# Timing of the head-output step in the software-pipelined cross-attention loop

A Trainium2 kernel in Tile, reviewed for correctness before it was run.

## The reference

~~~python
import numpy as np
import jax
import jax.numpy as jnp
def _softmax(x, axis=-1):
    return jax.nn.softmax(x, axis=axis)
def _gelu(x):
    return jax.nn.gelu(x, approximate=True)
def _silu(x):
    return jax.nn.silu(x)
def _sigmoid(x):
    return jax.nn.sigmoid(x)
def _layernorm(x, axis=-1, eps=1e-05):
    m = jnp.mean(x, axis=axis, keepdims=True)
    v = jnp.var(x, axis=axis, keepdims=True)
    return (x - m) / jnp.sqrt(v + eps)
def _scatter_add(tgt, idx, src, axis=0):
    return tgt.at[idx].add(src)
def _segment_sum(src, seg, n):
    return jax.ops.segment_sum(src, seg, n)
kernel_name = 'mk_decoder_preln_d1_seqx_r4_23ee3c'
def setup_inputs(seed: int=0):
    np.random.seed(seed)
    _w = jnp.asarray
    def _rec_inputs():
        import jax
        import jax.numpy as jnp
        _rk = jax.random.key(seed)
        x = 7.22e-05 + 1 * jax.random.normal(jax.random.fold_in(_rk, 1), (4, 512, 512), jnp.float32)
        _lenS = 512 - jax.random.randint(jax.random.fold_in(_rk, 7), (4,), 0, max(1, 512 // 4) + 1, jnp.int32)
        _lenS2 = 512 - jax.random.randint(jax.random.fold_in(_rk, 8), (4,), 0, max(1, 512 // 4) + 1, jnp.int32)
        _ctx_512P = jax.random.normal(jax.random.fold_in(_rk, 11), (4, 16, 128), jnp.float32)
        _ctx_512c = jax.random.dirichlet(jax.random.fold_in(_rk, 511), 0.3 * jnp.ones((16,), jnp.float32), (4, 512))
        _ctx_512t = jnp.einsum('bsk,bkd->bsd', _ctx_512c, _ctx_512P)
        _ctx_512t = _ctx_512t * jax.lax.rsqrt(jnp.mean(jnp.square(_ctx_512t)) + 1e-12) * 0.953939
        ctx_512 = -0.000514642 + 1.00011 * (_ctx_512t + 0.3 * jax.random.normal(jax.random.fold_in(_rk, 611), (4, 512, 128), jnp.float32))
        return (x, ctx_512)
    x, ctx_512 = _rec_inputs()
    def _L0_attn_setup():
        import jax, jax.numpy as jnp
        import numpy as np
        B, S, HID = (1, 1024, 512)
        NH, NKV, D = (16, 4, 128)
        QPG = NH // NKV
        GROUP = (QPG + 2) * D
        TOTAL = NKV * GROUP
        key = jax.random.key(seed)
        k0, k1, k2 = jax.random.split(key, 3)
        x = jax.random.normal(k0, (B, S, HID), dtype=jnp.float32)
        weight_qkv = jax.random.normal(k1, (TOTAL, HID), dtype=jnp.float32) * 0.02
        weight_proj = jax.random.normal(k2, (HID, NH * D), dtype=jnp.float32) * 0.02
        return {'x': x, 'weight_qkv': weight_qkv, 'weight_proj': weight_proj}
    _L0_attn_all = _L0_attn_setup()
    _L0_attn_in = {k: v for k, v in _L0_attn_all.items() if k in ('weight_qkv', 'weight_proj')}
    del _L0_attn_all
    def _L0_xattn_setup():
        import jax, jax.numpy as jnp
        import numpy as np
        import math
        NUM_Q_HEADS = 32
        NUM_KV_HEADS = 8
        key = jax.random.key(seed)
        k1, k2, k3 = jax.random.split(key, 3)
        B, S, E = (2, 512, 512)
        kv_E = NUM_KV_HEADS * (E // NUM_Q_HEADS)
        q = jax.random.normal(k1, (B, S, E), dtype=jnp.float32)
        k = jax.random.normal(k2, (B, S, kv_E), dtype=jnp.float32)
        v = jax.random.normal(k3, (B, S, kv_E), dtype=jnp.float32)
        return {'q': q, 'k': k, 'v': v}
    _L0_xattn_all = _L0_xattn_setup()
    _L0_xattn_in = {k: v for k, v in _L0_xattn_all.items() if k in ()}
    del _L0_xattn_all
    def _L0_ffn_setup():
        import jax, jax.numpy as jnp
        import numpy as np
        E = 8
        K = 2
        C = 512
        I = 352
        IS = I * 2
        B, T = (2, 512)
        key = jax.random.key(seed)
        ks = jax.random.split(key, 9)
        s = 0.02
        return {'x': jax.random.normal(ks[0], (B, T, C), dtype=jnp.float32), 'gate_w': jax.random.normal(ks[1], (E, C), dtype=jnp.float32) * s, 'w1': jax.random.normal(ks[2], (E, I, C), dtype=jnp.float32) * s, 'w2': jax.random.normal(ks[3], (E, I, C), dtype=jnp.float32) * s, 'w3': jax.random.normal(ks[4], (E, C, I), dtype=jnp.float32) * s, 'sw1': jax.random.normal(ks[5], (IS, C), dtype=jnp.float32) * s, 'sw2': jax.random.normal(ks[6], (IS, C), dtype=jnp.float32) * s, 'sw3': jax.random.normal(ks[7], (C, IS), dtype=jnp.float32) * s}
    _L0_ffn_all = _L0_ffn_setup()
    _L0_ffn_in = {k: v for k, v in _L0_ffn_all.items() if k in ('gate_w', 'w1', 'w2', 'w3', 'sw1', 'sw2', 'sw3')}
    del _L0_ffn_all
    return {'x': x, 'ctx_512': ctx_512, 'L0_attn_weight_qkv': _L0_attn_in['weight_qkv'], 'L0_attn_weight_proj': _L0_attn_in['weight_proj'], 'L0_ffn_gate_w': _L0_ffn_in['gate_w'], 'L0_ffn_w1': _L0_ffn_in['w1'], 'L0_ffn_w2': _L0_ffn_in['w2'], 'L0_ffn_w3': _L0_ffn_in['w3'], 'L0_ffn_sw1': _L0_ffn_in['sw1'], 'L0_ffn_sw2': _L0_ffn_in['sw2'], 'L0_ffn_sw3': _L0_ffn_in['sw3']}
def reference(x, ctx_512, L0_attn_weight_qkv, L0_attn_weight_proj, L0_ffn_gate_w, L0_ffn_w1, L0_ffn_w2, L0_ffn_w3, L0_ffn_sw1, L0_ffn_sw2, L0_ffn_sw3):
    import jax
    import jax.numpy as jnp
    def _L0_attn_ref(x, weight_qkv, weight_proj):
        import jax, jax.numpy as jnp
        import numpy as np
        B, S, HID = (1, 1024, 512)
        NH, NKV, D = (16, 4, 128)
        QPG = NH // NKV
        GROUP = (QPG + 2) * D
        TOTAL = NKV * GROUP
        b, s, _ = x.shape
        qkv = jnp.einsum('bsh,ph->bsp', x, weight_qkv).reshape(b, s, NKV, GROUP)
        q = qkv[..., :QPG * D].reshape(b, s, NKV, QPG, D)
        k = qkv[..., QPG * D:(QPG + 1) * D]
        v = qkv[..., (QPG + 1) * D:]
        scale = 1.0 / jnp.sqrt(jnp.float32(D))
        scores = jnp.einsum('bsgqd,btgd->bgqst', q, k) * scale
        causal = jnp.tril(jnp.ones((s, s), dtype=bool))
        scores = jnp.where(causal, scores, jnp.finfo(scores.dtype).min)
        attn = jax.nn.softmax(scores, axis=-1)
        out = jnp.einsum('bgqst,btgd->bsgqd', attn, v)
        out = out.reshape(b, s, NH * D)
        return jnp.einsum('bse,he->bsh', out, weight_proj)
    def _L0_xattn_ref(q, k, v):
        import jax, jax.numpy as jnp
        import numpy as np
        import math
        NUM_Q_HEADS = 32
        NUM_KV_HEADS = 8
        B, S, E = q.shape
        H, KV = (NUM_Q_HEADS, NUM_KV_HEADS)
        D = E // H
        G = H // KV
        scale = math.sqrt(D)
        qh = q.reshape(B, S, KV, G, D).transpose(0, 2, 3, 1, 4)
        kh = k.reshape(B, S, KV, D).transpose(0, 2, 1, 3)
        vh = v.reshape(B, S, KV, D).transpose(0, 2, 1, 3)
        scores = jnp.einsum('bkgsd,bktd->bkgst', qh, kh) / scale
        weights = jax.nn.softmax(scores, axis=-1)
        out = jnp.einsum('bkgst,bktd->bkgsd', weights, vh)
        return out.transpose(0, 3, 1, 2, 4).reshape(B, S, E)
    def _L0_ffn_ref(x, gate_w, w1, w2, w3, sw1, sw2, sw3):
        import jax, jax.numpy as jnp
        import numpy as np
        E = 8
        K = 2
        C = 512
        I = 352
        IS = I * 2
        B, T = (2, 512)
        Bq, Tq, Cq = x.shape
        xf = x.reshape(-1, Cq)
        logits = xf @ gate_w.T
        probs = jax.nn.softmax(logits.astype(jnp.float32), axis=-1)
        topk_p, topk_i = jax.lax.top_k(probs, K)
        comb = (jax.nn.one_hot(topk_i, E, dtype=jnp.float32) * topk_p[..., None]).sum(axis=1).astype(x.dtype)
        h1 = jnp.einsum('nc,eic->eni', xf, w1)
        h2 = jnp.einsum('nc,eic->eni', xf, w2)
        h = jax.nn.silu(h1) * h2
        eo = jnp.einsum('eni,eci->enc', h, w3)
        y = jnp.einsum('enc,ne->nc', eo, comb).reshape(Bq, Tq, Cq)
        sh = jax.nn.silu(xf @ sw1.T) * (xf @ sw2.T) @ sw3.T
        return y + sh.reshape(Bq, Tq, Cq)
    x = x + _L0_attn_ref(_layernorm(x, axis=-1), L0_attn_weight_qkv, L0_attn_weight_proj)
    x = x + _L0_xattn_ref(_layernorm(x, axis=-1), ctx_512, ctx_512)
    x = x + _L0_ffn_ref(_layernorm(x, axis=-1), L0_ffn_gate_w, L0_ffn_w1, L0_ffn_w2, L0_ffn_w3, L0_ffn_sw1, L0_ffn_sw2, L0_ffn_sw3)
    return x
_drawn_inputs = setup_inputs
def setup_inputs(seed=0):
    import zlib
    import numpy as np
    out = dict(_drawn_inputs(seed))
    spreads = {}
    factors = {'L0_ffn_gate_w': 7.285,
     'L0_ffn_w1': 6.287,
     'L0_ffn_w2': 6.159,
     'L0_ffn_w3': 6.161,
     'L0_ffn_sw1': 8.0,
     'L0_ffn_sw2': 8.0,
     'L0_ffn_sw3': 8.0}
    for name, (base, spread) in spreads.items():
        noise = np.random.default_rng([zlib.crc32(name.encode()), seed]).standard_normal(out[name].shape)
        drawn = base * np.exp(spread * noise) if base else spread * noise
        out[name] = jnp.asarray(drawn.astype(out[name].dtype))
    for name, factor in factors.items():
        out[name] = (out[name] * factor).astype(out[name].dtype)
    return out
~~~

## The kernel before

This version passed the check below.

Parts that the change does not touch are left out, as marked.

~~~python
from contextlib import ExitStack
import concourse.bass as bass
import concourse.tile as tile
from concourse import mybir
from concourse.masks import make_causal_mask, make_identity
from concourse._compat import with_exitstack
F32 = mybir.dt.float32
BF16 = mybir.dt.bfloat16
AF = mybir.ActivationFunctionType
ALU = mybir.AluOpType
AX = mybir.AxisListType
PSUM = bass.MemoryType.PSUM
P = 128
B, S, HID = 4, 512, 512
NT = S // P
NC = HID // P
NKV, QPG, D = 4, 4, 128
XKV, XG, XD = 8, 4, 16
E, I = 8, 352
IS = 2 * I
NI = -(-IS // P)
TT = B * NT
NTILE = (2 * B * S + E * (P - 1)) // P
I32 = mybir.dt.int32
IC = [(0, 128), (128, 128), (256, 96)]
EPS = 1e-5
MASK = -3.0e38
# ... lines 28 to 43 left out
):
    nc = tc.nc
    const = ctx.enter_context(tc.tile_pool(name="const", bufs=1))
    xpool = ctx.enter_context(tc.tile_pool(name="xpool", bufs=1))
    small = ctx.enter_context(tc.tile_pool(name="small", bufs=4))
    ident = const.tile([P, P], F32, tag="ident", name="ident")
    make_identity(nc, ident)
    maskf = const.tile([P, P], F32, tag="maskf", name="maskf")
    make_causal_mask(nc, maskf, mask_val=MASK)
    ones16 = const.tile([P, P], BF16, tag="ones16", name="ones16")
    nc.gpsimd.memset(ones16, 1.0)
    tri16 = const.tile([P, P], BF16, tag="tri16", name="tri16")
# ... lines 56 to 64 left out
    column = const.tile([P, P], F32, tag="column", name="column")
# ... lines 66 to 72 left out
    back = const.tile([P, TT], F32, tag="back", name="back")
# ... lines 74 to 80 left out
    rownum = const.tile([P, 1], F32, tag="rownum", name="rownum")
# ... lines 82 to 88 left out
    mults = const.tile([P, E, TT], F32, tag="mults", name="mults")
# ... lines 90 to 96 left out
    tileno = const.tile([P, NTILE, E], F32, tag="tileno", name="tileno")
# ... lines 98 to 104 left out
    mhalf = const.tile([P, NT], F32, tag="mhalf", name="mhalf")
    nc.gpsimd.memset(mhalf, -0.5)
    before = const.tile([P, E, E], F32, tag="before", name="before")
# ... lines 108 to 118 left out
    class Ordered:
        def __init__(self, engine):
            self.engine = engine
        def __getattr__(self, name):
            def call(*args, **kw):
                i = getattr(self.engine, name)(*args, **kw)
                if pinned or pinned_mm and self is tensor:
                    tc.keep_in_program_order(i)
                return i
# ... lines 128 to 131 left out
    xb = [xpool.tile([P, NT, HID], F32, tag=f"x{b}", name=f"x{b}") for b in range(B)]
    def norm_parts(b, dst, vector, gpsimd, engine):
        mv = small.tile([P, NT, 2], F32, tag="mv", name=f"mv{b}")
        def moments(s):
            st = small.tile([P, 6], F32, tag="st", name=f"st{b}_{s}")
            vector.bn_stats(st, xb[b][:, s, :])
            vector.bn_aggr(mv[:, s, :], st)
        def apply():
            rstd = small.tile([P, NT], F32, tag="rstd", name=f"rstd{b}")
            vector.tensor_scalar(rstd, mv[:, :, 1], EPS, None, ALU.add)
            gpsimd.tensor_tensor(rstd, rstd, mhalf, ALU.pow)
            for s in range(NT):
# ... lines 144 to 152 left out
    QSCALE = float(1.0 / D**0.5)
    OFF = [0, 128, 384, 768]
    fpool = ctx.enter_context(tc.tile_pool(name="ffn", bufs=1))
    dram = ctx.enter_context(tc.tile_pool(name="dram", bufs=1, space=bass.MemoryType.DRAM))
    normed = dram.tile([B * S + 1, HID], F32, tag="normed", name="normed")
    late_pj = ctx.enter_context(ExitStack())
    pj = late_pj.enter_context(tc.tile_pool(name="proj", bufs=1, side="right"))
    late_wp = ctx.enter_context(ExitStack())
    wp = late_wp.enter_context(tc.tile_pool(name="wattn", bufs=1))
    NB = 4
    cqTs, ckTs, vpad, ctxs = [], [], [], []
    cxn = cxnT = ctxT = rows0 = rows1 = None
    def heads(t):
        return t.rearrange("(h r) s -> h r s", r=32)
    def quarter(t, n):
        return t[:, n * P : (n + 1) * P]
    def five(tag, name, parts=(1,) * 5):
        t = wp.tile([P, 5 * S], F32, tag=tag, name=name)
# ... lines 171 to 201 left out
    with ExitStack() as ph:
        p2 = ph.enter_context(tc.tile_pool(name="a2", bufs=2))
        ps = ph.enter_context(tc.tile_pool(name="aps", bufs=2, space=PSUM))
# ... lines 205 to 207 left out
        wv = wp.tile([P, NC, NKV, D], F32, tag="wv", name="wv")
        wqk, wpr = [], []
        for g in range(NKV):
            t = wp.tile([P, NC, (QPG + 1) * D], F32, tag=f"wqk{g}", name=f"wqk{g}")
# ... lines 212 to 219 left out
            t = pj.tile([P, QPG, HID], F32, tag=f"wpr{g}", name=f"wpr{g}")
# ... lines 221 to 232 left out
        def norm(b):
            xns[b] = [
                p2.tile([P, HID], F32, tag="xn", name=f"xn{b}_{s}", bufs=4)
# ... lines 236 to 241 left out
        def norm_first():
            xns[0], parts = [], []
            def moments(s):
                st = small.tile([P, 6], F32, tag="st", name=f"fst{s}")
                mv = small.tile([P, 2], F32, tag="fmv", name=f"fmv{s}")
                rstd = small.tile([P, 1], F32, tag="frstd", name=f"frstd{s}")
                vector.bn_stats(st, xb[0][:, s, :])
                vector.bn_aggr(mv, st)
                vector.tensor_scalar(rstd, mv[:, 1:2], EPS, None, ALU.add)
                nc.gpsimd.tensor_tensor(rstd, rstd, mhalf[:, 0:1], ALU.pow)
                parts.append((mv, rstd))
            def apply(s):
                mv, rstd = parts[s]
                xn = p2.tile([P, HID], F32, tag="xn", name=f"xn0_{s}", bufs=4)
# ... lines 256 to 264 left out
        def turn(b, s):
            if s == 0:
                xnTs[b] = p2.tile([P, NC, S], F32, tag="xnT", name=f"xnT{b}", bufs=1)
            t = ps.tile([P, NC, P], F32, tag="t", name=f"xt{b}_{s}")
# ... lines 269 to 271 left out
        def product(name, operands, done):
            held = []
            def job(k, lhsT, rhs):
                if k == 0:
                    held.append(ps.tile([P, S], F32, tag="mm", name=name))
# ... lines 277 to 285 left out
        def values(b):
            jobs, vs[b] = [], {}
            for s in range(NT):
                def done(t, s=s):
                    v = p2.tile([P, NKV, D], F32, tag="v", name=f"v{b}_{s}", bufs=5)
# ... lines 291 to 304 left out
        def project(b, g, h):
            def done(t):
                if h == QPG:
                    kT = p2.tile([P, S], F32, tag="kT", name=f"kT{b}_{g}")
                    nc.scalar.copy(kT, t)
                    kTs[b, g] = kT
                else:
                    qT = p2.tile([P, S], F32, tag="qT", name=f"qT{b}_{g}_{h}", bufs=3)
# ... lines 313 to 332 left out
        def scores(u):
            b, g, h = u
            qT, kT = qTs.pop(u), kTs[b, g]
            pr = p2.tile([P, 10 * P], F32, tag="pr", name=f"pr{b}_{g}_{h}")
            nmx = small.tile([P, NT], F32, tag="nmx", name=f"nmx{b}_{g}_{h}")
            sm = small.tile([P, NT], F32, tag="sm", name=f"sm{b}_{g}_{h}")
            def part(i):
                n = (i + 1) * P
                sc = ps.tile([P, S], F32, tag="sc", name=f"sc{b}_{g}_{h}_{i}")
# ... lines 342 to 357 left out
            def divide():
                rs = small.tile([P, NT], F32, tag="rs", name=f"rs{b}_{g}_{h}")
                nc.vector.reciprocal(rs, sm)
                for j in range(NT):
                    w = pr[:, OFF[j] : OFF[j] + (j + 1) * P]
                    nc.vector.tensor_scalar(w, w, rs[:, j : j + 1], None, ALU.mult)
            return pr, [lambda i=i: part(i) for i in range(NT)], divide
        def attend(u, pr):
            b, g, h = u
            prT = p2.tile([P, NT, S], F32, tag="prT", name=f"prT{b}_{g}_{h}", bufs=1)
            def part(i):
                t = ps.tile([P, NC, P], F32, tag="t", name=f"tp{b}_{g}_{h}_{i}")
# ... lines 370 to 375 left out
            def last():
                po = ps.tile([P, S], F32, tag="po", name=f"po{b}_{g}_{h}")
# ... lines 378 to 385 left out
                o = pj.tile([P, S], F32, tag="oT", name=f"oT{b}_{g}_{h}", bufs=NKV * QPG)
# ... lines 387 to 395 left out
        for job in project(0, 0, QPG) + project(0, 0, 0):
            job()
        waiting, ahead, held = values(0), [], None
        first = norm_parts(0, lambda s: xns[B][s], nc.vector, nc.gpsimd, nc.vector)
        def enter_tile(s):
            t = ps.tile([P, S], F32, tag="t", name=f"tx0_{s}")
# ... lines 402 to 420 left out
        def claim_tokens():
            nonlocal cxnT
            cxnT = wp.tile([P, NC, S], F32, tag="wv", name="cxnT")
# ... lines 424 to 429 left out
        def norm_tokens():
            xns[B] = [
                p2.tile([P, HID], F32, tag="xn", name=f"cxn0_{s}", bufs=4)
# ... lines 433 to 451 left out
        for _ in range(2):
            waiting.pop(0)()
        for n, u in enumerate(units + [None]):
            between, turns = [lambda: None] * NT, []
            take = 4 if u is not None else len(waiting)
            vals = []
            if u is not None:
                b, g, h = u
                pr, between, divide = scores(u)
                if (b, g) == (0, 0):
                    take = (6, 8, 0, 0)[h]
                elif h == QPG - 1 and g < NKV - 1 and n > 12:
                    take = 0
                if b > 0 and (g, h) == (0, 0):
                    vals = values(b)
                    waiting[:0] = vals[:NC]
                    del vals[:NC]
                if b == B - 1 and g * QPG + h > 10:
                    turns = [(lambda s: lambda: enter_tile(s))(g * QPG + h - 12)]
                if (g, h) == (NKV - 1, 1) and b + 1 < B:
                    norm(b + 1)
                if h + 1 < QPG:
# ... lines 474 to 478 left out
            room = [1, 1, 1, 1, 1, 1, 0, 2] if held else [1, 1, 1, 1, 0, 0, 0, 0]
            total = min(take, len(waiting)) + len(ahead) + (8 if turns and b + 1 < B else 0)
            for k in (1, 2, 0, 3, 7, 5, 4) * 2:
                room[k] += sum(room) < total
            for k in (5, 4, 0, 3, 2, 1) * 2:
                room[k] -= sum(room) > total and room[k] > 0
            steps = attend(*held) if held else []
            for k in range(2 * NT):
                if k < NT:
                    between[k]()
                    if turns:
                        turns.pop(0)()
                        if not turns and b + 1 < B:
                            ahead = project(b + 1, 0, QPG) + project(b + 1, 0, 0)
                elif steps:
                    steps.pop(0)()
                for _ in range(room[k]):
                    late = k == NT - 1 and g == NKV - 1 and h == QPG - 1 and ahead
                    some = waiting if late and waiting else ahead or waiting
                    if some:
                        some.pop(0)()
# ... lines 500 to 502 left out
            for step in steps:
                step()
            if u is not None:
                divide()
                if b == B - 1:
# ... lines 508 to 511 left out
            if held:
                b_, g_, h_ = held[0]
                if h_ == QPG - 1 and (b_, g_) != (B - 1, NKV - 1):
                    waiting += output(b_, g_)
            for job in vals:
                job()
            held = (u, pr) if u is not None else None
        assert not waiting
        last_outs = [outs[B - 1, g] for g in range(NKV)]
    probs = fpool.tile([P, TT, E], F32, tag="probs", name="probs")
    ranks = fpool.tile([P, TT, E], F32, tag="ranks", name="ranks")
    gate = fpool.tile([P, NC, E], F32, tag="gate", name="gate")
    HALF = P // 2
    late_sh = ctx.enter_context(ExitStack())
    def open_shared():
        nonlocal sh, sw12, swl, sw3, hT
        sh = late_sh.enter_context(tc.tile_pool(name="shared", bufs=1, side="right"))
        sw12 = sh.tile([P, NC, 2, IS - HALF], F32, tag="sw12", name="sw12")
        swl = sh.tile([P, NC, 2, HALF], F32, tag="swl", name="swl")
        sw3 = sh.tile([P, NI, HID], F32, tag="sw3", name="sw3")
        hT = [sh.tile([P, S], F32, tag=f"hT{j}", name=f"shT{j}") for j in range(NI)]
# ... lines 533 to 540 left out
        return [lambda to=to, of=of: sync.dma_start(to, of) for to, of in moves]
    sh = sw12 = swl = sw3 = hT = None
    fnTs = {}
    def group(jobs, bank, name, operands, done):
# ... lines 545 to 562 left out
    def shared_jobs(b, bank):
        jobs = []
        fn = fnTs[b]
        for j in range(NI - 1):
            sl = []
            def gate_(t, j=j, sl=sl):
                sl.append(sh.tile([P, S], F32, tag="sl", name=f"sl{b}_{j}", bufs=2))
# ... lines 570 to 584 left out
        def both(t):
            sl = sh.tile([P, S], F32, tag="sl", name=f"sl{b}_l", bufs=2)
# ... lines 587 to 611 left out
    with ExitStack() as ph:
        p1 = ph.enter_context(tc.tile_pool(name="c1", bufs=1))
        p2 = ph.enter_context(tc.tile_pool(name="c2", bufs=2))
        ps = ph.enter_context(tc.tile_pool(name="cps", bufs=1, space=PSUM))
        NU = B * XKV
        xn, *more = five("wqk3", "cxn", (4, 1))
        xn = xn.rearrange("p (s d) -> p s d", s=NT)
        for b in range(2, B):
            more.append(p1.tile([P, S], F32, tag=f"ctx{b}", name=f"ctx{b}"))
# ... lines 621 to 623 left out
        def single(name):
            return ps.tile([P, S], F32, tag="s1", name=name, bufs=3)
# ... lines 626 to 634 left out
        def row_maxima(n, step, mm, tag="s1"):
            q, k = cqTs[n % NB], ckTs[n % NB]
            s, gp = divmod(step, 2)
            if step == 0:
                nmxs[n] = p2.tile([P, NT, XG], F32, tag="nmx", name=f"cnmx{n}")
            scs = [
                ps.tile([P, S], F32, tag=tag, name=f"s1_{n}_{step}_{i}", bufs=3)
# ... lines 642 to 661 left out
        def shift(n):
# ... lines 663 to 666 left out
            m = p2.tile([NT * XG, P], F32, tag="m", name=f"cm{n}")
# ... lines 668 to 673 left out
        def weights(n, step, mm, tag="s2"):
            q, k = cqTs[n % NB], ckTs[n % NB]
            t, gp = step // 2, 1 - step % 2
            scs = [
                ps.tile([P, S], F32, tag=tag, name=f"s2_{n}_{step}_{i}", bufs=3)
                for i in range(2)
            ]
            ws = [
                p2.tile([P, S], F32, tag="w", name=f"w{n}_{step}_{i}", bufs=10)
# ... lines 683 to 705 left out
                    rhs=ws[h],
                    start=t == 0,
                    stop=t == NT - 1,
                )
        def take(n, po):
            oT = p2.tile([P, S], F32, tag="oT", name=f"coT{n}")
            scalar.copy(oT, po)
            return oT
        def add_heads(n, oT):
            b, kv = divmod(n, XKV)
            t = single(f"to{n}")
            for s in range(NT):
                tensor.transpose(quarter(t, s), oT[:, s * P : (s + 1) * P], ident)
            t = t.rearrange("p (s g d) -> p s g d", s=NT, d=32)
            rs = p2.tile([P, NT, XG], F32, tag="rs", name=f"crs{n}")
            vector.reciprocal(rs, t[:, :, :, XD])
            o = p2.tile([P, NT, XG, XD], F32, tag="o", name=f"co{n}")
            vector.tensor_tensor(
                o,
                t[:, :, :, 0:XD],
                rs.unsqueeze(3).to_broadcast([P, NT, XG, XD]),
                ALU.mult,
            )
            xs = xb[b][:, :, kv * 64 : (kv + 1) * 64]
            gpsimd.tensor_tensor(xs, xs, o.rearrange("p s g d -> p s (g d)"), ALU.add)
        def route(b):
            parts = norm_parts(
                b, lambda s: xn[:, s, :], vector, gpsimd, vector if b == B - 1 else gpsimd
            )
            def tokens(s):
                if s == 0:
                    fnTs[b] = sh.tile([P, NC, S], F32, tag="fnT", name=f"fnT{b}")
                t = single(f"tf{b}_{s}")
                for c in range(NC):
                    tensor.transpose(quarter(t, c), xn[:, s, c * P : (c + 1) * P], ident)
                scalar.copy(
                    fnTs[b][:, :, s * P : (s + 1) * P],
                    t.rearrange("p (c d) -> p c d", c=NC),
                )
                if s == NT - 1:
                    sync.dma_start(
                        normed[b * S : (b + 1) * S].rearrange("(s p) d -> p s d", p=P), xn
                    )
            return parts, [lambda s=s: tokens(s) for s in range(NT)]
        def logits(b, bank, then):
            held = []
            def part(s):
                if s == 0:
                    t = bank(f"lg{b}")[:, 0 : NT * E]
                    held.append(t.rearrange("p (s e) -> p s e", e=E))
                for c in range(NC):
                    tensor.matmul(
                        held[0][:, s, :],
                        lhsT=fnTs[b][:, c, s * P : (s + 1) * P],
                        rhs=gate[:, c, :],
                        start=c == 0,
                        stop=c == NC - 1,
                    )
                if s == NT - 1:
                    then(held[0])
            return [lambda s=s: part(s) for s in range(NT)]
        def choose(b, lg):
            full = [P, NT, E, E]
            mx = small.tile([P, NT], F32, tag="gmx", name=f"gmx{b}")
            pb = small.tile([P, NT, E], F32, tag="pb", name=f"pb{b}")
            gt = small.tile(full, F32, tag="gt", name=f"gt{b}", bufs=1)
            ge = small.tile(full, F32, tag="ge", name=f"ge{b}", bufs=1)
            mine = pb.unsqueeze(3).to_broadcast(full)
            theirs = pb.unsqueeze(2).to_broadcast(full)
            these = slice(b * NT, (b + 1) * NT)
            def exp():
                vector.tensor_reduce(mx, lg, AX.X, ALU.max)
                vector.tensor_tensor(
                    pb, lg, mx.unsqueeze(2).to_broadcast([P, NT, E]), ALU.subtract
                )
                scalar.activation(pb, pb, AF.Exp)
            def divide():
                vector.tensor_reduce(mx, pb, AX.X, ALU.add)
                vector.reciprocal(mx, mx)
                vector.tensor_tensor(
                    pb, pb, mx.unsqueeze(2).to_broadcast([P, NT, E]), ALU.mult
                )
                vector.tensor_copy(probs[:, these, :], pb)
            def compare():
                vector.tensor_tensor(gt, theirs, mine, ALU.is_gt)
                vector.tensor_tensor(ge, theirs, mine, ALU.is_ge)
            def count():
                vector.tensor_tensor(
                    ge, ge, before.unsqueeze(1).to_broadcast(full), ALU.mult
                )
                vector.tensor_tensor(gt, gt, ge, ALU.max)
                vector.tensor_reduce(ranks[:, these, :], gt, AX.X, ALU.add)
            exp()
            return [divide, compare, count]
        LAG = 14
        SWAP = 8 * XKV + 16
        spare = ["fill", "s2", "s2", "s2"]
        def bank(name):
            tag = "fill" if busy else spare[0]
            spare.append(spare.pop(0))
            return ps.tile([P, S], F32, tag=tag, name=name, bufs=3 if tag == "s2" else 1)
        jobs, fill, po, last, oT = [], [], None, None, None
        for s in range(NT):
            group(
                fill,
                bank,
                f"pl{s}",
                [
                    (last_outs[g][h][:, s * P : (s + 1) * P], wpr[g][:, h, :])
                    for g in range(0 if s > 0 else NKV - 1, NKV)
                    for h in range(QPG)
                ],
                add_to(B - 1, s),
            )
        def run(some, count):
            for job in some[:count]:
                if job is not None:
                    job()
            del some[:count]
        busy = True
        moments, turn = [], []
        pinned = True
        def finish(pair):
            gather(*pair)
            return (pair[0], take(*pair[:2])) if pair[3] == NT - 1 else None
        for i in range(0, LAG, 2):
            n, step = divmod(i, 8)
            mm = []
            after = [row_maxima(n, step + k, mm, f"s{k + 1}") for k in range(2)]
            run(mm, 4)
            run(after, 2)
            run(fill, 2)
            if n > 0 and step == 0:
                shift(n - 1)
            if step == 2:
                prepare(n + 1)
        for i in range(LAG, NU * 8):
            n, step = divmod(i, 8)
            m, mstep = divmod(i - LAG, 8)
            whole = step % 2 == 0
            if i == SWAP:
                run(fill, len(fill))
                late_pj.close()
                loads = open_shared()
            mm1, mm2 = [], []
            ws, exps = weights(m, mstep, mm2)
            reduce = row_maxima(n, step, mm1)
            for j in range(2):
                mm2[j]()
                mm1[j]()
            exps()
            reduce()
            if whole:
                run(fill, -(-2 * len(fill) // (SWAP - i)) if i < SWAP else 2)
            elif last is not None:
                oT = finish(last)
            if step == 0:
                shift(n - 1)
            if n < NU - 1 and step == 3:
                prepare(n + 1)
            b, u = divmod(n, XKV)
            if b < B - 1:
                if u == XKV - 3 and step == 0:
                    moments, turn = enter(b + 1)
                if u >= XKV - 3 and moments:
                    run(moments, 1)
                if whole and (u == XKV - 2 and step > 3 or u == XKV - 1):
                    run(turn, 1 if u == XKV - 2 or step == 0 else 2)
            if mstep == 0:
                nextpo = ps.tile([P, S], F32, tag="po", name=f"cpo{m}")
            if whole:
                held = ws
            else:
                po = nextpo
                last = (m, po, ws + held, mstep // 2)
            if oT is not None and mstep == 2:
                add_heads(*oT)
                if oT[0] % XKV == XKV - 1:
                    b = oT[0] // XKV
                    parts, tokens = route(b)
                    jobs += parts + [None] * (4 if b > 0 else 2)
                    for job in tokens:
                        jobs += [(job,)] + [None] * (b > 0)
                    def more(b=b):
                        fill.extend(logits(b, bank, lambda lg: jobs.extend(choose(b, lg))))
                        fill.extend(shared_jobs(b, bank))
                    jobs.append(more)
                oT = None
            if jobs and not isinstance(jobs[0], tuple):
                run(jobs, 1)
            elif jobs and whole:
                jobs.pop(0)[0]()
            if i > SWAP:
                run(loads, 1)
        for i in range(NU * 8 - LAG, NU * 8, 2):
            m, mstep = divmod(i, 8)
            mm = []
            ws, exps = zip(*[weights(m, mstep + k, mm, f"s{2 - k}") for k in range(2)])
            run(mm, 4)
            run(list(exps), 2)
            run(fill, 2)
            if i == NU * 8 - LAG:
                shift(NU - 1)
            oT = finish(last) or oT
            if mstep == 0:
                po = ps.tile([P, S], F32, tag="po", name=f"cpo{m}")
            last = (m, po, ws[1] + ws[0], mstep // 2)
            if mstep == 2:
                add_heads(*oT)
                oT = None
            run(jobs, 2)
        run(fill, 4)
        oT = finish(last)
        busy = False
        run(fill, 4)
        add_heads(*oT)
        run(jobs, len(jobs))
        parts, tokens = route(B - 1)
        run(parts, len(parts))
        run(fill, len(fill) - 10)
        chosen = []
        parts = logits(B - 1, single, lambda lg: chosen.extend(choose(B - 1, lg)))
        for s in range(NT):
            tokens[s]()
            run(fill, 1)
            if s > 0:
                parts[s - 1]()
        run(fill, 1)
        parts[NT - 1]()
        run(chosen, len(chosen))
        run(fill, len(fill))
        pinned = pinned_mm = False
    late_wp.close()
    wall = ctx.enter_context(tc.tile_pool(name="wall", bufs=1))
    w1all = wall.tile([P, E, NC, I], F32, tag="w1all", name="w1all")
    w2all = wall.tile([P, E, NC, I], F32, tag="w2all", name="w2all")
    slots, gains = [], []
    with ExitStack() as ph:
        ps = ph.enter_context(tc.tile_pool(name="dps", bufs=1, space=PSUM))
        pd = ph.enter_context(ExitStack())
        p2 = pd.enter_context(tc.tile_pool(name="d2", bufs=1))
        sel = p2.tile([P, TT, E], BF16, tag="sel", name="sel")
        nc.vector.tensor_scalar(sel, ranks, 1.5, None, ALU.is_lt)
        pos = ps.tile([P, TT, E], F32, tag="pos", name="pos")
        nc.tensor.matmul(pos, lhsT=tri16, rhs=sel, start=True, stop=False)
        for d in range(1, TT):
            nc.tensor.matmul(
                pos[:, d:, :],
                lhsT=ones16,
                rhs=sel[:, : TT - d, :],
                start=False,
                stop=d == TT - 1,
            )
        tot = ps.tile([P, E], F32, tag="tot", name="tot")
        for d in range(TT):
            nc.tensor.matmul(
                tot, lhsT=ones16, rhs=sel[:, d, :], start=d == 0, stop=d == TT - 1
            )
        full = p2.tile([P, E, TT], F32, tag="full", name="full")
        nc.vector.tensor_tensor(
            full, tot.unsqueeze(2).to_broadcast([P, E, TT]), mults, ALU.is_gt
        )
        ntile = p2.tile([P, E], F32, tag="ntile", name="ntile")
        nc.vector.tensor_reduce(ntile, full, AX.X, ALU.add)
        ahead = p2.tile([P, E, E], F32, tag="ahead", name="ahead")
        nc.vector.tensor_tensor(
            ahead, before, ntile.unsqueeze(1).to_broadcast([P, E, E]), ALU.mult
        )
        first = p2.tile([P, E], F32, tag="first", name="first")
        nc.vector.tensor_reduce(first, ahead, AX.X, ALU.add)
        end = p2.tile([P, E], F32, tag="end", name="end")
        nc.vector.tensor_tensor(end, first, ntile, ALU.add)
        past = p2.tile([P, NTILE, E], F32, tag="past", name="past")
        nc.vector.tensor_tensor(
            past, tileno, end.unsqueeze(1).to_broadcast([P, NTILE, E]), ALU.is_ge
        )
        whose = p2.tile([P, NTILE], F32, tag="whose", name="whose")
        nc.vector.tensor_reduce(whose, past, AX.X, ALU.add)
        owner = fpool.tile([P, NTILE], I32, tag="owner", name="owner")
        nc.vector.tensor_scalar(owner, whose, float(E - 1), None, ALU.min)
        nc.vector.tensor_scalar(first, first, float(P), None, ALU.mult)
        slot = p2.tile([P, TT, E], F32, tag="slot", name="slot")
        nc.vector.tensor_tensor(
            slot, pos, first.unsqueeze(1).to_broadcast([P, TT, E]), ALU.add
        )
        for k in range(2):
            mine = p2.tile([P, TT, E], F32, tag="mine", name=f"mine{k}")
            nc.vector.scalar_tensor_tensor(
                mine, ranks, float(k), slot, ALU.is_equal, ALU.mult
            )
            at = p2.tile([P, TT], F32, tag="at", name=f"at{k}")
            nc.vector.tensor_reduce(at, mine, AX.X, ALU.add)
            t = fpool.tile([P, TT], I32, tag=f"slots{k}", name=f"slots{k}")
            nc.vector.tensor_copy(t, at)
            slots.append(t)
            nc.vector.scalar_tensor_tensor(
                mine, ranks, float(k), probs, ALU.is_equal, ALU.mult
            )
            t = fpool.tile([P, TT], F32, tag=f"gains{k}", name=f"gains{k}")
            nc.vector.tensor_reduce(t, mine, AX.X, ALU.add)
            gains.append(t)
        TT2 = 2 * TT
        both = p2.tile([P, TT2], I32, tag="both", name="both")
        for k in range(2):
            nc.vector.tensor_copy(both[:, k * TT : (k + 1) * TT], slots[k])
        parts = []
        for op, value in ((ALU.bitwise_and, P - 1), (ALU.arith_shift_right, 7)):
            i = p2.tile([P, TT2], I32, tag=f"i{value}", name=f"i{value}")
            nc.vector.tensor_scalar(i, both, value, None, op)
            f = p2.tile([P, TT2], F32, tag=f"f{value}", name=f"f{value}")
            nc.vector.tensor_copy(f, i)
            parts.append(f)
        place, tile_ = parts
        pick = ps.tile([P, 5, NTILE], F32, tag="pick", name="pick")
        tiles = tileno[:, :, 0]
        for k in range(2):
            half = slice(k * TT, (k + 1) * TT)
            at_place = p2.tile([P, TT, P], BF16, tag="at_place", name=f"at_place{k}")
            in_tile = p2.tile([P, TT, NTILE], BF16, tag="in_tile", name=f"in_tile{k}")
            nums = p2.tile([P, TT, 5, NTILE], BF16, tag="nums", name=f"nums{k}")
            nc.vector.tensor_tensor(
                in_tile,
                tiles.unsqueeze(1).to_broadcast([P, TT, NTILE]),
                tile_[:, half].unsqueeze(2).to_broadcast([P, TT, NTILE]),
                ALU.is_equal,
            )
            nc.vector.tensor_tensor(
                at_place,
                column.unsqueeze(1).to_broadcast([P, TT, P]),
                place[:, half].unsqueeze(2).to_broadcast([P, TT, P]),
                ALU.is_equal,
            )
            nc.vector.tensor_scalar(nums[:, :, 0], in_tile, rownum, None, ALU.mult)
            nc.vector.tensor_tensor(
                nums[:, :, 1],
                in_tile,
                back.unsqueeze(2).to_broadcast([P, TT, NTILE]),
                ALU.mult,
            )
            rest = gains[k]
            for i in range(3):
                g = p2.tile([P, TT], BF16, tag=f"g{i}", name=f"g{k}_{i}")
                nc.vector.tensor_copy(g, rest)
                nc.vector.tensor_tensor(
                    nums[:, :, 2 + i],
                    in_tile,
                    g.unsqueeze(2).to_broadcast([P, TT, NTILE]),
                    ALU.mult,
                )
                if i < 2:
                    left = p2.tile([P, TT], F32, tag=f"left{i}", name=f"left{k}_{i}")
                    nc.vector.tensor_tensor(left, rest, g, ALU.subtract)
                    rest = left
            for d in range(TT):
                nc.tensor.matmul(
                    pick,
                    lhsT=at_place[:, d],
                    rhs=nums[:, d],
                    start=k == 0 and d == 0,
                    stop=k == 1 and d == TT - 1,
                )
        own = p2.tile([P, NTILE], F32, tag="own", name="own")
        nc.vector.tensor_scalar(own, pick[:, 0], float(B * S), None, ALU.add)
        picked = fpool.tile([P, NTILE], I32, tag="picked", name="picked")
        nc.vector.scalar_tensor_tensor(picked, pick[:, 1], float(P), own, ALU.mult, ALU.add)
        gain = fpool.tile([P, NTILE], F32, tag="gain", name="gain")
# ... lines 1072 to 1075 left out
        rx = ctx.enter_context(tc.tile_pool(name="rx", bufs=2))
# ... lines 1077 to 1080 left out
        def gather_rows(t):
            xg = rx.tile([P, HID], F32, tag="xg", name=f"xg{t}", bufs=4)
            nc.gpsimd.indirect_dma_start(
                out=xg,
                out_offset=None,
                in_=normed,
                in_offset=bass.IndirectOffsetOnAxis(ap=picked[:, t : t + 1], axis=0),
            )
            xgs[t] = xg
        def turn_rows(t, ps, bufs=2):
            xT = rx.tile([P, NC, P], F32, tag="xT", name=f"xT{t}")
            bank = ps.tile([P, NC, P], F32, tag="t", name=f"xt{t}", bufs=bufs)
# ... lines 1093 to 1096 left out
        jobs = shared_jobs(
            B - 1, lambda name: ps.tile([P, S], F32, tag="fill", name=name, bufs=4)
# ... lines 1099 to 1109 left out
    with ExitStack() as ph:
        wl = ph.enter_context(tc.tile_pool(name="wall3", bufs=1, side="right"))
        p2 = ph.enter_context(tc.tile_pool(name="r2", bufs=2))
        ps = ph.enter_context(tc.tile_pool(name="rps", bufs=2, space=PSUM))
        w3all = wl.tile([P, E, len(IC), HID], F32, tag="w3all", name="w3all")
# ... lines 1115 to 1131 left out
        def project(t, e, w, tag):
            h = ps.tile([P, I], F32, tag=tag, name=f"{tag}_{t}")
# ... lines 1134 to 1142 left out
        def turn_hidden(t, hm):
            ht = ps.tile([P, len(IC), P], F32, tag="ht", name=f"ht{t}", bufs=1)
            for ic, (i0, m) in enumerate(IC):
                tensor.transpose(ht[:m, ic, :], hm[:, i0 : i0 + m], ident)
            hT = p2.tile([P, len(IC), P], F32, tag="hT", name=f"hT{t}")
# ... lines 1148 to 1150 left out
        def leave(t, e, hT):
            y = ps.tile([P, HID], F32, tag="y", name=f"y{t}", bufs=1)
# ... lines 1153 to 1160 left out
            yo = p2.tile([P, HID], F32, tag="yo", name=f"yo{t}")
            nc.scalar.activation(yo, y, AF.Copy, scale=gain[:, t : t + 1])
            nc.gpsimd.indirect_dma_start(
                out=rows,
                out_offset=bass.IndirectOffsetOnAxis(ap=picked[:, t : t + 1], axis=0),
                in_=yo,
                in_offset=None,
                bounds_check=B * S - 1,
                oob_is_err=False,
                compute_op=ALU.add,
            )
        BEHIND = 4
        pinned_mm = True
        late = []
        for t in range(NTILE):
# ... lines 1176 to 1179 left out
            sl = p2.tile([P, I], F32, tag="sl", name=f"sl{t}")
            nc.scalar.activation(sl, h1, AF.Silu)
            count = 0 if t < BEHIND else 2 if len(late) > 1 and t % 4 == 0 and t > 8 else 1
            now, late = late[:count], late[count:]
            turned = [(u, o, turn_hidden(u, hm)) for u, o, hm in now[:1]]
# ... lines 1185 to 1187 left out
            hm = p2.tile([P, I], F32, tag="hm", name=f"hm{t}", bufs=BEHIND + 2)
# ... lines 1189 to 1208 left out
):
# ... lines 1210 to 1227 left out
    for name, a in laid.items():
        a = np.ascontiguousarray(a)
        arrays[f"in_{name}"] = a
        args.append(
            nc.dram_tensor(
# ... lines 1233 to 1235 left out
    args.append(nc.dram_tensor("out_0", (B, S, HID), F32, kind="ExternalOutput").ap())
# ... lines 1237 to 1241 left out
~~~

## The change

The cross-attention loop runs row maxima for one head group, exponentials and gathers for an earlier one, and the normalise-and-add step `add_heads` for the one before that. This version issues `add_heads` at `mstep == 4` instead of `mstep == 2`. The ScalarE copy made by `take` gets two more steps to finish before TensorE transposes its result. Routing and the shared-expert work for a finished batch follow from the same place, two steps later.

~~~diff
--- before.py
+++ after.py
@@ -877,9 +877,9 @@
                 held = ws
             else:
                 po = nextpo
                 last = (m, po, ws + held, mstep // 2)
-            if oT is not None and mstep == 2:
+            if oT is not None and mstep == 4:
                 add_heads(*oT)
                 if oT[0] % XKV == XKV - 1:
                     b = oT[0] // XKV
                     parts, tokens = route(b)
~~~

## The check

The check is the build for the chip, then a run in the instruction-level simulator with its race detector on. The run must end, and the outputs must be finite and agree with the reference within bounds. The ways it can end:

A. it passes
B. a data race: two accesses to the same memory (SBUF, PSUM or DRAM) that nothing orders, a PSUM bank conflict among them
C. a semaphore race: a wait that different increments can meet, or an increment or clear that is not ordered with a wait and can change what the wait sees
D. deadlock or hang: instructions wait on each other for ever, whether the build finds the cycle, the simulator stops, or the run times out
E. NaN or inf turns up in an output or on the way
F. wrong values: finite, but they differ from the reference by more than the check allows
G. a read of memory that was never written or still holds another tile's data, or an access out of bounds
H. the build refuses the kernel: no space, an operand or instruction that the hardware rules do not allow, or a check of the builder such as low-precision accumulation
I. the chip stops the program with an error

## The review, before the run

**Life of `oT` in the main loop (least trusted).** `LAG = 14`, so `mstep = (step + 2) % 8` and the two have equal parity. `whole` is true on even steps. Every odd step with a pending `last` runs `oT = finish(last)`. `finish` returns a pair only when `pair[3] == NT - 1`, and otherwise returns None.

Trace of the first unit:
- i=21 (m=0, mstep 7): `last = (0, po, ..., 3)`.
- i=23 (m=1, mstep 1): `finish` gathers quarter 3 and returns `(0, take(...))`, so `oT` is set. Then `last = (1, po, ..., 0)`.
- i=24 (mstep 2): the old condition fired here. The new one does not.
- i=25 (mstep 3): `oT = finish(last)` with `pair[3] == 0` returns None, and the pair is lost.
- i=26 (mstep 4): `oT is not None` is false.

`oT` is therefore live only from the odd step at mstep 1 to the odd step at mstep 3. The only even step between them is mstep 2. The new branch is never taken in any trip.

The last main trip, i=255 (m=30, mstep 1), sets `oT` for unit 29. The tail keeps it with `oT = finish(last) or oT` and still tests `mstep == 2`. Only units 29, 30 and 31 reach `add_heads`, so 29 of 32 are dropped.

**What the dropped branch carried.** `route(b)` for b = 0, 1, 2 is called only there, after units 7, 15 and 23. Without it:
- the `normed` rows of those batches are never stored;
- `logits`, `choose` and `shared_jobs` for them never enter `fill`;
- `probs[:, these, :]` and `ranks[:, these, :]` are written only for tiles 12 to 15 of 16.

`route(B - 1)` after the tail still runs.

**Build.** Nothing in the Python trips. `jobs` stays empty, and `run(fill, len(fill) - 10)` on an empty list is harmless. `fnTs[B - 1]` is set by `tokens[0]` before `logits` and `shared_jobs` use it. Both tail calls of `add_heads(*oT)` have a pair. `probs` and `ranks` each have a first write, so each gets a slot.

**Slots and order.** The `coT` tiles (two buffers) of the dropped units are written and never read, so they are released after their write. Fewer `s1` and fill banks are requested than before. `po` is still read by `take` before it is reused. Dependencies on the remaining accesses are still tracked, so no new race or cycle appears.

**What the simulator meets.** `probs` and `ranks` sit in `fpool`, a single-buffer pool opened before any other pool is closed and open to the end, and each is the only tile of its tag, so their unwritten columns hold the NaN fill and not another tile's data. `tensor_scalar(sel, ranks, 1.5, None, ALU.is_lt)` reads NaN in 12 of 16 token tiles. The comparison itself can give a finite 0.

The multiply of `is_equal` by `probs` then computes 0 times NaN, so `gains` becomes NaN. That spreads through `g`, `nums`, the `pick` matmul and `gain`.

If NaN were tolerated that far, all 1536 unrouted tokens would get slot 0 in both choices. Their row numbers would be summed into one `picked` entry far outside `normed`. `gather_rows` would use that entry, so an out-of-bounds access is the rival first failure. A simulator that reports unwritten reads directly would also give G. The output rows of batches 0 to 2 also miss the residual and shared-expert result.

**Checked and safe.** Self-attention, `enter`, `shift`, `prepare`, the weight loads after `SWAP` and the pool swap do not depend on `oT`. The transposes and the PSUM read in `add_heads` are unchanged where it does run.

The drop of `oT` is certain from the code. The open question is whether the failure is reported as NaN or as an unwritten or out-of-bounds read. NaN arises before the gather.

Chances: A 1%, B 2%, C 0%, D 3%, E 50%, F 5%, G 34%, H 4%, I 1%.

Forecast: E.

## The result

The version read memory that it had not written, or went out of bounds.

~~~text
RuntimeError: Attempt to read data for sbuf tensor ranks_4943 (id: 575) accessed memory that's partially uninitialized
~~~

## The repair

A later version passed the same check. Against the failing version:

~~~diff
--- before.py
+++ after.py
@@ -852,19 +852,19 @@
             reduce = row_maxima(n, step, mm1)
             for j in range(2):
                 mm2[j]()
                 mm1[j]()
             exps()
             reduce()
             if whole:
                 run(fill, -(-2 * len(fill) // (SWAP - i)) if i < SWAP else 2)
             elif last is not None:
-                oT = finish(last)
+                oT = finish(last) or oT
             if step == 0:
                 shift(n - 1)
             if n < NU - 1 and step == 3:
                 prepare(n + 1)
             b, u = divmod(n, XKV)
             if b < B - 1:
                 if u == XKV - 3 and step == 0:
                     moments, turn = enter(b + 1)
                 if u >= XKV - 3 and moments:
~~~

## Why

The diff moves the test for `add_heads` from `mstep == 2` to `mstep == 4` and leaves alone the line that holds the pending result. That line, `oT = finish(last)`, overwrites `oT` on every odd step that has a pending `last`. `finish` returns a pair only when `pair[3] == NT - 1`; otherwise it returns None.

With `LAG = 14`, `mstep` has the parity of `i`. Trace the first unit:
- i=21 (m=0, mstep 7) stores `last = (0, po, ..., 3)`.
- i=23 (m=1, mstep 1): `finish` gathers the last quarter and sets `oT` for unit 0. The trip then stores a `last` whose fourth field is 0.
- i=24 (mstep 2): the old test fired here; the new one does not.
- i=25 (mstep 3): `finish` gathers quarter 0 of unit 1 and returns None, which erases the pair.
- i=26 (mstep 4): the test finds `oT` None.

The pattern repeats every eight trips, so the branch is never taken in the main loop. The pair set at i=255 (unit 29) survives because the tail uses `oT = finish(last) or oT`. The tail and the code after it call `add_heads` for units 29, 30 and 31 only, so units 0 to 28 are dropped.

The same branch holds the `route(b)` call for b = 0, 1 and 2, and the `more` job that queues `logits` and then `choose`. In `choose`, `vector.tensor_reduce(ranks[:, these, :], gt, AX.X, ALU.add)` is the only write to `ranks` in the code shown, with `these` covering four of the 16 token tiles. Only batch 3 still runs it, after the tail, so columns 12 to 15 are written and 0 to 11 are not.

The tool message calls `ranks` partially uninitialized, which is this state. The message names no instruction. By the code, the first reader is `nc.vector.tensor_scalar(sel, ranks, 1.5, None, ALU.is_lt)`, which reads the whole tile. The other reads shown are the `scalar_tensor_tensor` calls on `mine`; the first needs `slot`, which comes from `pos` and so from `sel`, and the later ones reuse that `mine` tile or its slot.

The repair is one line, `oT = finish(last) or oT`. `finish` is still called first, so the gather of each quarter still runs. When it returns None, the pair from mstep 1 is kept. At mstep 4 the branch runs `add_heads`, routes a finished batch and sets `oT = None`. Every unit from 0 to 28 then passes through the branch again, and `ranks` and `probs` are filled for all batches. The first route falls at m=8, mstep 4, that is i=82, after `open_shared` at `SWAP` = 80.

This cures the cause: it restores the lost work and does not merely initialise the tile. `mstep == 4` stays as it was in the failing version, so the later position is workable in itself. No other line changed, and the repaired version passed the same check.

The evidence does not settle which later symptoms would have followed had the read been allowed: NaN through `gains`, a bad gather index, or wrong output. None of these was reached.

## On a chip

The fault would do harm on a chip, by the code: 29 of 32 head groups are never added to `xb`, and routing for three batches works from columns of `ranks` and `probs` that this kernel never wrote. A wild value in `picked` could be an index outside `normed` in `gather_rows`. What the unwritten columns would hold on a chip, and so which symptom comes first, is not run.

## The review in hindsight

The review found the cause exactly. It showed that `oT` lives only from mstep 1 to mstep 3, that the new branch is never taken, that 29 of 32 units are dropped, and that `ranks` is written only for tiles 12 to 15. It then chose E, with G at 34%.

The step that went wrong is "`tensor_scalar(sel, ranks, 1.5, None, ALU.is_lt)` reads NaN in 12 of 16 token tiles." The forecast of E rested on the simulator letting an unwritten SBUF read through as a value. The alternative, which the review's closing paragraph leaves open, got one sentence of its own: "A simulator that reports unwritten reads directly would also give G."

The closing argument, "NaN arises before the gather", compared E with the later of two G events. The earlier one was the unwritten read of `ranks`, which the review had just quoted. That read comes before the multiply by `probs` that would make `gains` NaN, and the comparison that does the read can itself give a finite 0. The order of readers in the code therefore placed an unwritten read ahead of any NaN passed on by arithmetic. The code alone could not show whether the tool would stop at that read.

A smaller omission: the sentence on lost output, right about the residual and shared-expert result of batches 0 to 2, does not add that batch 3 loses units 24 to 28, by the review's own count.

## What to carry to other kernels

When a consumer in a software pipeline is moved to a later step, find every assignment to the variable that carries its input and check that none between the producer and the new step can discard the pending value. A main loop that assigns plainly where its tail uses `x or old` deserves a trace of one unit through all steps. If a branch can go dead, list the tiles, and the parts of tiles, written only through it and find their first reader in code order: here the simulator stopped on a partly unwritten SBUF tile rather than letting NaN flow on.
